# A change to a kernel

A Trainium2 kernel in Tile for eight cores. Each change is traced through the code before it is run; then its result is given, and at the end why.

## The inputs

From the reference program:

~~~python
kernel_name = 'mk_xattn_ffn_d1_seqx_r4_258176'
~~~

The reference program's inputs, by name, type and shape, before any split over the cores:

~~~text
x: bfloat16 [32, 100, 256]
ctx_1024: bfloat16 [32, 361, 256]
L0_xattn_Wq: bfloat16 [256, 256]
L0_xattn_bq: bfloat16 [256]
L0_xattn_Wk: bfloat16 [256, 256]
L0_xattn_bk: bfloat16 [256]
L0_xattn_Wv: bfloat16 [256, 256]
L0_xattn_bv: bfloat16 [256]
L0_xattn_gamma: bfloat16 [256]
L0_xattn_beta: bfloat16 [256]
L0_ffn_ln_g: bfloat16 [256]
L0_ffn_ln_b: bfloat16 [256]
L0_ffn_rW: bfloat16 [256, 8]
L0_ffn_rb: bfloat16 [8]
L0_ffn_W1: bfloat16 [8, 256, 512]
L0_ffn_b1: bfloat16 [8, 512]
L0_ffn_W2: bfloat16 [8, 512, 256]
L0_ffn_b2: bfloat16 [8, 256]
~~~

## The kernel

This version passes the check below.

~~~python
from concourse import mybir
import concourse.bass as bass
from concourse.libnrt import (
    PhysicalAddress,
    get_dma_mask_from_physical,
    logical_to_physical_core_id,
)
F = mybir.ActivationFunctionType
A = mybir.AluOpType
X = mybir.AxisListType.X
BF = mybir.dt.bfloat16
F32 = mybir.dt.float32
I32 = mybir.dt.int32
EPS = 1e-5
NB, SQ, SK, D, H, DH, E, HF = 4, 100, 361, 256, 16, 16, 8, 512
T = NB * SQ
KW = 368
CORES = ("core_a", "core_b", "hbm")
def input_shard_spec():
    return {"x": (CORES, None, None), "ctx_1024": (CORES, None, None)}
def rows(t):
    return t[:].flatten_outer_dims()
def to_rank0(arm):
    rank = arm.logical % 8
    dst = logical_to_physical_core_id(arm.logical - rank, arm.node_id_4 & 1, trn_type="TRN2")
    pa = PhysicalAddress.from_phys(dst)
    assert pa.rid == arm.pa.rid
    masks = []
    for r in range(1, 8):
        src = logical_to_physical_core_id(arm.logical - rank + r, arm.node_id_4 & 1, trn_type="TRN2")
        masks.append(get_dma_mask_from_physical(src, dst))
    incs = sum(bin(m).count("1") for m in masks)
    return rank, pa, masks[rank - 1] if rank else 0, incs
def kernel(tc, ins, outs):
    nc = tc.nc
    with (
        tc.sbuf_pool(name="const", bufs=1) as cp,
        tc.sbuf_pool(name="work", bufs=2) as wk,
        tc.psum_pool(name="ps_st", bufs=2) as ps_st,
        tc.psum_pool(name="ps_mm", bufs=3) as ps_mm,
        tc.psum_pool(name="ps_av", bufs=1) as ps_av,
        tc.manual_schedule(engines={mybir.EngineType.Pool, mybir.EngineType.PE, mybir.EngineType.DVE, mybir.EngineType.Activation, mybir.EngineType.SP}),
    ):
        fast_path(tc, nc, ins, outs, cp, wk, ps_st, ps_mm, ps_av)
def fast_path(tc, nc, ins, outs, cp, wk, ps_st, ps_mm, ps_av):
    x = cp.tile([128, NB, D], BF, name="x")
    xin = rows(ins["x"])
    for b in range(NB):
        n = 4 if b < NB - 1 else 3
        nc.sync.dma_start(out=x[0:32 * n, b, :], in_=bass.AP(tensor=xin.tensor, offset=b * SQ * D, ap=[[25 * D, n], [D, 32], [1, D]]))
    nc.scalar.dma_start(out=x[96:121, NB - 1, :], in_=xin[NB * SQ - 25:NB * SQ, :])
    nc.scalar.dma_start(out=x[121:128, NB - 1, :], in_=xin[0:7, :])
    wn = {}
    for n in ("k", "q", "v"):
        wn[n] = cp.tile([128, 2, D], BF, name="wn" + n)
        nc.scalar.dma_start(out=wn[n][:], in_=ins["L0_xattn_W" + n][:].rearrange("(c p) i -> p c i", p=128))
    cT = [cp.tile([128, 2, KW], BF, name=f"cT{b}") for b in range(NB)]
    starts = [0, SK, 2 * SK, NB * SK - KW]
    ctx = rows(ins["ctx_1024"])
    for b in range(NB):
        nc.sync.dma_start_transpose(out=cT[b][:], in_=ctx[starts[b]:starts[b] + KW, :])
    ones = cp.tile([128, 128], BF, name="ones")
    nc.gpsimd.memset(ones[:], 1.0)
    ident = cp.tile([128, 128], BF, name="ident")
    nc.gpsimd.affine_select(out=ident[:], in_=ones[:], pattern=[[-1, 128]], compare_op=A.is_equal, fill=0.0, base=0, channel_multiplier=1)
    sel = cp.tile([128, 4, 25], BF, name="sel")
    nc.gpsimd.tensor_copy(sel[:], ident[:].rearrange("p (g r) -> p g r", r=32)[:, :, 0:25])
    mh = cp.tile([128, 2 * NB], F32, name="mh")
    nc.gpsimd.memset(mh[:], -0.5)
    mi = cp.tile([128, 4], I32, name="mi")
    nc.gpsimd.iota(mi[:], pattern=[[-16, 4]], base=64, channel_multiplier=1)
    vr = cp.tile([38, 128], BF, name="vr")
    nc.scalar.dma_start(out=vr[32:34, :], in_=ins["L0_xattn_bq"][:].rearrange("(c p) -> c p", p=128))
    nc.scalar.dma_start(out=vr[34:36, :], in_=ins["L0_ffn_ln_g"][:].rearrange("(c p) -> c p", p=128))
    nc.scalar.dma_start(out=vr[36:38, :], in_=ins["L0_ffn_ln_b"][:].rearrange("(c p) -> c p", p=128))
    nc.scalar.dma_start(out=vr[0:32, :], in_=ins["L0_ffn_b1"][:].rearrange("e (c p) -> (e c) p", p=128))
    mi2 = cp.tile([128, 4], I32, name="mi2")
    nc.vector.tensor_scalar(mi2[:], mi[:], 63, None, A.bitwise_and)
    mask = cp.tile([128, 4], F32, name="mask")
    nc.vector.tensor_scalar(mask[:], mi2[:], 16.0, None, A.is_lt)
    mv1 = cp.tile([128, NB, 2], F32, name="mv1")
    rs1 = cp.tile([128, NB], F32, name="rs1")
    dec = cp.tile([128, NB, D], BF, name="dec")
    def ln1(lo, hi):
        for b in range(lo, hi):
            st = wk.tile([128, 6], F32, name="bst")
            nc.vector.bn_stats(st[:], x[:, b, :])
            nc.vector.bn_aggr(mv1[:, b, :], st[:])
        ve1 = wk.tile([128, NB], F32, name="ve1")
        nc.vector.tensor_scalar(ve1[:, lo:hi], mv1[:, lo:hi, 1], EPS, None, A.add)
        nc.gpsimd.tensor_tensor(rs1[:, lo:hi], ve1[:, lo:hi], mh[:, lo:hi], A.pow)
        for b in range(lo, hi):
            nc.vector.tensor_scalar(dec[:, b, :], x[:, b, :], mv1[:, b, 0:1], rs1[:, b:b + 1], A.subtract, A.mult)
    ln1(0, 1)
    bv = cp.tile([128, D], BF, name="bv")
    gam = cp.tile([128, D], BF, name="gam")
    bet = cp.tile([128, D], BF, name="bet")
    rb = cp.tile([SQ, E], BF, name="rb")
    for t, n in ((bv, "L0_xattn_bv"), (bet, "L0_xattn_beta"), (gam, "L0_xattn_gamma"), (rb, "L0_ffn_rb")):
        nc.sync.dma_start(out=t[:], in_=ins[n][:].partition_broadcast(t.shape[0]))
    rW = cp.tile([128, 2, E], BF, name="rW")
    nc.sync.dma_start(out=rW[:], in_=ins["L0_ffn_rW"][:].rearrange("(c p) e -> p c e", p=128))
    b2 = cp.tile([E, D], BF, name="b2")
    nc.sync.dma_start(out=b2[:], in_=ins["L0_ffn_b2"][:, :])
    w1 = [cp.tile([128, 4, 2, HF], BF, name=f"w1{h}") for h in range(2)]
    w2 = [cp.tile([128, 4, 4, D], BF, name=f"w2{h}") for h in range(2)]
    for h in range(2):
        es = slice(4 * h, 4 * h + 4)
        nc.sync.dma_start(out=w1[h][:], in_=ins["L0_ffn_W1"][es].rearrange("e (c p) f -> p e c f", p=128))
        nc.sync.dma_start(out=w2[h][:], in_=ins["L0_ffn_W2"][es].rearrange("e (c p) f -> p e c f", p=128))
    wT = {}
    def wtrans(n, eng):
        wT[n] = cp.tile([128, 2, D], BF, name="wT" + n)
        p = ps_mm.tile([128, 2, D], BF, name="mm")
        for i in range(2):
            for o in range(2):
                nc.tensor.transpose(p[:, i, 128 * o:128 * o + 128], wn[n][:, o, 128 * i:128 * i + 128], ident[:])
        eng(wT[n][:], p[:])
    wtrans("k", nc.scalar.copy)
    vps = ps_mm.tile([128, 38], BF, name="mm")
    nc.tensor.transpose(vps[:], vr[:], ident[0:38, 0:38])
    vT = cp.tile([128, 38], F32, name="vT")
    nc.vector.tensor_copy(vT[:], vps[:])
    b1c = lambda e, c: vT[:, 4 * e + c:4 * e + c + 1]
    bqc = lambda c: vT[:, 32 + c:33 + c]
    lgc = lambda c: vT[:, 34 + c:35 + c]
    lbc = lambda c: vT[:, 36 + c:37 + c]
    wtrans("q", nc.scalar.copy)
    kT = [cp.tile([128, 2, KW], BF, name=f"kT{b}") for b in range(NB)]
    va = [cp.tile([128, 3, H, 32], BF, name=f"va{b}") for b in range(NB)]
    for b in range(NB):
        nc.gpsimd.memset(va[b][:, :, :, DH:32], 0.0)
        nc.gpsimd.memset(va[b][:, :, :, DH:DH + 1], 1.0)
    unit = cp.tile([1, 4, 32], BF, name="unit")
    nc.gpsimd.memset(unit[:], 0.0)
    nc.gpsimd.memset(unit[:, :, DH:DH + 1], 1.0)
    NP = 8
    pts = [cp.tile([128, 3 * 800], BF, name=f"pt{i}") for i in range(NP)]
    io8 = cp.tile([SQ, E], F32, name="io8")
    io8i = cp.tile([SQ, E], I32, name="io8i")
    nc.gpsimd.iota(io8i[:], pattern=[[1, E]], base=0, channel_multiplier=0)
    nc.gpsimd.tensor_copy(io8[:], io8i[:])
    ee = cp.tile([SQ, NB], F32, name="ee")
    nc.gpsimd.memset(ee[:], 2.718281828459045)
    zz = cp.tile([E, 400], BF, name="zz")
    nc.gpsimd.memset(zz[:], 0.0)
    qm = [cp.tile([128, 2, 4, 100 * n], BF, name=f"qm{i}") for i, n in enumerate((1, 3))]
    def qproj(i):
        lo, hi = ((0, 1), (1, 4))[i]
        n = 100 * (hi - lo)
        dps = ps_mm.tile([128, 2, 512], BF, name="mm")
        for b in range(lo, hi):
            for c in range(2):
                nc.tensor.transpose(dps[:, c, (b - lo) * 128:(b - lo + 1) * 128], dec[:, b, 128 * c:128 * c + 128], ident[:])
        dT = cp.tile([128, 2, n], BF, name=f"dT{i}")
        for c in range(2):
            nc.vector.tensor_copy(dT[:, c, :].rearrange("p (g r) -> p g r", r=25), dps[:, c, 0:128 * (hi - lo)].rearrange("p (g r) -> p g r", r=32)[:, :, 0:25])
        for o in range(2):
            qps = ps_mm.tile([128, n], F32, name="mm")
            for c in range(2):
                nc.tensor.matmul(qps[:], wT["q"][:, c, 128 * o:128 * o + 128], dT[:, c, :], start=c == 0, stop=c == 1)
            qs = wk.tile([128, n], BF, name=f"qs{i}")
            nc.scalar.activation(qs[:], qps[:], F.Identity, bias=bqc(o))
            for m in range(4):
                nc.vector.tensor_scalar(qm[i][:, o, m, :], qs[:], mask[:, m:m + 1], None, A.mult)
    def qmask(b, r, o):
        return qm[0][r, o, :, :] if b == 0 else qm[1][r, o, :, (b - 1) * SQ:b * SQ]
    xb = cp.tile([128, NB, D], F32, name="xb")
    x1 = cp.tile([128, NB, D], F32, name="x1")
    mv2 = cp.tile([128, NB, 2], F32, name="mv2")
    mv3 = cp.tile([128, NB, 2], F32, name="mv3")
    rcd = cp.tile([128, NB, H], F32, name="rcd")
    s0 = cp.tile([128, NB, D], BF, name="s0")
    lg = cp.tile([SQ, NB, E], F32, name="lg")
    zT = [cp.tile([128, 2, 2 * SQ], BF, name=f"zT{g}") for g in range(2)]
    def kproj(b):
        for o in range(2):
            kps = ps_mm.tile([128, KW], F32, name="mm")
            for c in range(2):
                nc.tensor.matmul(kps[:], wT["k"][:, c, 128 * o:128 * o + 128], cT[b][:, c, :], start=c == 0, stop=c == 1)
            if b == 0:
                nc.scalar.copy(kT[b][:, o, :], kps[:])
            else:
                nc.vector.tensor_copy(kT[b][:, o, :], kps[:])
    def vproj(b):
        for c3 in range(3):
            vps = ps_mm.tile([128, D], F32, name="mm")
            for c in range(2):
                nc.tensor.matmul(vps[:], cT[b][:, c, 120 * c3:120 * c3 + 128], wT["v"][:, c, :], start=c == 0, stop=c == 1)
            nc.vector.tensor_tensor(va[b][:, c3, :, 0:DH], vps[:].rearrange("p (h d) -> p h d", h=H), bv[:].rearrange("p (h d) -> p h d", h=H), A.add)
        if b == NB - 1:
            nc.gpsimd.memset(va[b][0:KW - SK, 0, :, :], 0.0)
    def krows(b, c3):
        return 120 if c3 < 2 else (121 if b < NB - 1 else 128)
    def scores(b, o):
        pt = pts[(2 * b + o) % NP]
        for c3 in range(3):
            st = ps_st.tile([128, 2, 512], F32, name="st")
            for j in range(2):
                r = slice(64 * j, 64 * j + 64)
                nc.tensor.matmul(st[:, j, 0:400], kT[b][r, o, 120 * c3:120 * c3 + 128], qmask(b, r, o), start=True, stop=True)
            nc.scalar.activation(pt[:, 800 * c3:800 * c3 + 800].rearrange("p (j n) -> p j n", j=2), st[:, :, 0:400], F.Exp)
    def values(b, o, avp):
        pt = pts[(2 * b + o) % NP]
        if o == 0:
            nc.tensor.matmul(avp[:, 4 * SQ:512], unit[:].rearrange("p g c -> p (g c)"), ones[0:1, 0:512 - 4 * SQ], start=True, stop=True)
        for m in range(4):
            for c3 in range(3):
                k = krows(b, c3)
                for j in range(2):
                    g = 2 * o + j
                    c = 800 * c3 + 400 * j + 100 * m
                    nc.tensor.matmul(avp[32 * g:32 * g + 32, SQ * m:SQ * m + SQ], va[b][0:k, c3, 4 * g + m, :], pt[0:k, c:c + SQ], start=c3 == 0, stop=c3 == 2)
    def post(b):
        g, gb = divmod(b, 2)
        avp = avs[b]
        nc.gpsimd.tensor_tensor(xb[:, b, :], x[:, b, :], bet[:], A.add)
        tp = wk.tile([128, H, 32], F32, name="tp")
        nc.vector.transpose(out=tp[:], in_=avp[:].rearrange("p (r j) -> p j r", j=H))
        nc.vector.reciprocal(rcd[:, b, :], tp[:, :, DH])
        yield
        z = wk.tile([128, D], F32, name="z")
        nc.vector.tensor_tensor(z[:].rearrange("q (h d) -> q h d", h=H), tp[:, :, 0:DH], rcd[:, b, :].unsqueeze(2).to_broadcast([128, H, DH]), A.mult)
        r = wk.tile([128, D], F32, name="r")
        nc.vector.tensor_tensor(r[:], z[:], dec[:, b, :], A.add)
        st = wk.tile([128, 6], F32, name="bst")
        nc.vector.bn_stats(st[:], r[:])
        nc.vector.bn_aggr(mv2[:, b, :], st[:])
        ve = wk.tile([128, 1], F32, name="ve")
        nc.vector.tensor_scalar(ve[:], mv2[:, b, 1:2], EPS, None, A.add)
        rs = wk.tile([128, 1], F32, name="rs")
        nc.gpsimd.tensor_tensor(rs[:], ve[:], mh[:, 0:1], A.pow)
        yield
        n = wk.tile([128, D], F32, name="n")
        nc.vector.scalar_tensor_tensor(n[:], r[:], mv2[:, b, 0:1], gam[:], A.subtract, A.mult)
        nc.vector.scalar_tensor_tensor(x1[:, b, :], n[:], rs[:], xb[:, b, :], A.mult, A.add)
        yield
        st = wk.tile([128, 6], F32, name="bst")
        nc.vector.bn_stats(st[:], x1[:, b, :])
        nc.vector.bn_aggr(mv3[:, b, :], st[:])
        ve = wk.tile([128, 2], F32, name="ve3")
        nc.vector.tensor_scalar(ve[:, 0:1], mv3[:, b, 1:2], EPS, None, A.add)
        nc.vector.tensor_scalar(ve[:, 1:2], mv3[:, b, 1:2], 1.0 + EPS, EPS * EPS, A.mult, A.add)
        rs3 = wk.tile([128, 2], F32, name="rs3")
        nc.gpsimd.tensor_tensor(rs3[:], ve[:], mh[:, 0:2], A.pow)
        yield
        zn = wk.tile([128, D], BF, name="zn")
        nc.vector.tensor_scalar(zn[:], x1[:, b, :], mv3[:, b, 0:1], rs3[:, 1:2], A.subtract, A.mult)
        y = wk.tile([128, D], F32, name="y")
        nc.gpsimd.tensor_scalar(y[:], x1[:, b, :], mv3[:, b, 0:1], rs3[:, 0:1], A.subtract, A.mult)
        nc.gpsimd.tensor_tensor(s0[:, b, :], y[:], x1[:, b, :], A.add)
        yield
        zps = ps_mm.tile([128, 2, 128], BF, name="mm")
        for c in range(2):
            nc.tensor.transpose(zps[:, c, :], zn[:, 128 * c:128 * c + 128], ident[:])
        for c in range(2):
            nc.vector.tensor_scalar(zT[g][:, c, gb * SQ:(gb + 1) * SQ].rearrange("p (g r) -> p g r", r=25), zps[:, c, :].rearrange("p (g r) -> p g r", r=32)[:, :, 0:25], lgc(c), lbc(c), A.mult, A.add)
        yield
        lps = ps_mm.tile([SQ, E], F32, name="mm")
        for c in range(2):
            nc.tensor.matmul(lps[:], zT[g][:, c, gb * SQ:(gb + 1) * SQ], rW[:, c, :], start=c == 0, stop=c == 1)
        nc.vector.tensor_tensor(lg[:, b, :], lps[:], rb[:], A.add)
    wb = [cp.tile([128, 2, E, SQ], BF, name=f"wb{g}") for g in range(2)]
    wrT = [cp.tile([E, 2 * SQ], BF, name=f"wrT{g}") for g in range(2)]
    def route(g):
        bs = slice(2 * g, 2 * g + 2)
        m8 = wk.tile([SQ, 2, 8], F32, name="m8")
        ix = wk.tile([SQ, 2, 8], mybir.dt.uint32, name="ix")
        for i in range(2):
            nc.vector.max(m8[:, i, :], lg[:, 2 * g + i, :])
            nc.vector.max_index(ix[:, i, :], m8[:, i, :], lg[:, 2 * g + i, :])
        dl = wk.tile([SQ, 2], F32, name="dl")
        nc.vector.tensor_tensor(dl[:], m8[:, :, 1], m8[:, :, 0], A.subtract)
        e2 = wk.tile([SQ, 2], F32, name="e2")
        nc.gpsimd.tensor_tensor(e2[:], ee[:, 0:2], dl[:], A.pow)
        yield
        ixf = wk.tile([SQ, 2, 2], F32, name="ixf")
        nc.vector.tensor_copy(ixf[:], ix[:, :, 0:2])
        oh = wk.tile([SQ, 2, 2, E], F32, name="oh")
        for k in range(2):
            nc.vector.tensor_tensor(oh[:, k], io8[:].unsqueeze(1).to_broadcast([SQ, 2, E]), ixf[:, :, k:k + 1].to_broadcast([SQ, 2, E]), A.is_equal)
        dn = wk.tile([SQ, 2], F32, name="dn")
        nc.vector.tensor_scalar(dn[:], e2[:], 1.0, 1e-8, A.add, A.max)
        wt = wk.tile([SQ, 2, 2], F32, name="wt")
        nc.vector.reciprocal(wt[:, :, 0], dn[:])
        nc.vector.tensor_tensor(wt[:, :, 1], wt[:, :, 0], e2[:], A.mult)
        for k in range(2):
            nc.vector.tensor_tensor(oh[:, k], oh[:, k], wt[:, :, k:k + 1].to_broadcast([SQ, 2, E]), A.mult)
        wrt = wk.tile([SQ, 2, E], BF, name="wrt")
        nc.vector.tensor_tensor(wrt[:], oh[:, 0], oh[:, 1], A.add)
        yield
        wps = ps_mm.tile([E, 2, SQ], BF, name="mm")
        for i in range(2):
            nc.tensor.transpose(wps[:, i, :], wrt[:, i, :], ident[0:SQ, 0:SQ])
        nc.vector.tensor_copy(wrT[g][:], wps[:].rearrange("e b t -> e (b t)"))
        for i in range(2):
            yield
            for eh in range(2):
                wps = ps_mm.tile([128, 4, SQ], F32, name="mm")
                for e in range(4):
                    ex = 4 * eh + e
                    nc.tensor.matmul(wps[:, e, :], wrt[:, i, ex:ex + 1].to_broadcast([SQ, 128]), ident[0:SQ, 0:SQ], start=True, stop=True)
                (nc.scalar.copy if g == 0 else nc.vector.tensor_copy)(wb[g][:, i, 4 * eh:4 * eh + 4, :], wps[:])
    mine = [cp.tile([SQ, 2, D], BF, name=f"mine{g}") for g in range(2)]
    N = 2 * SQ
    def ffn(g):
        acc = ps_mm.tile([128, 2, N], F32, name="mm")
        nc.tensor.matmul(acc[:], zz[:, 0:128], zz[:], start=True, stop=False, skip_group_check=True)
        for o in range(2):
            nc.tensor.matmul(acc[:, o, :], b2[:, 128 * o:128 * o + 128], wrT[g][:], start=False, stop=False, skip_group_check=True)
        for e in range(E):
            yield
            hp = ps_st.tile([128, 2, 512], F32, name="st")
            hid = wk.tile([128, 4, N], BF, name="hid")
            for f in range(4):
                for c in range(2):
                    nc.tensor.matmul(hp[:, f // 2, N * (f % 2):N * (f % 2) + N], w1[e // 4][:, e % 4, c, 128 * f:128 * f + 128], zT[g][:, c, :], start=c == 0, stop=c == 1)
            for f in range(4):
                nc.scalar.activation(hid[:, f, :], hp[:, f // 2, N * (f % 2):N * (f % 2) + N], F.Gelu, bias=b1c(e, f))
            hw = wk.tile([128, 4, N], BF, name="hw")
            nc.vector.tensor_tensor(hw[:].rearrange("p f (b t) -> p f b t", b=2), hid[:].rearrange("p f (b t) -> p f b t", b=2), wb[g][:, :, e, :].unsqueeze(1).to_broadcast([128, 4, 2, SQ]), A.mult)
            for o in range(2):
                for f in range(4):
                    last = e == E - 1 and f == 3
                    nc.tensor.matmul(acc[:, o, :], w2[e // 4][:, e % 4, f, 128 * o:128 * o + 128], hw[:, f, :], start=False, stop=last, skip_group_check=True)
        yield
        oT = wk.tile([128, 2, N], BF, name="oT")
        nc.vector.tensor_copy(oT[:], acc[:])
        fps = ps_mm.tile([SQ, 2, D], F32, name="mm")
        for i in range(2):
            nc.tensor.matmul(fps[:, i, :], sel[:].rearrange("p g r -> p (g r)"), s0[:, 2 * g + i, :], start=True, stop=False)
            for o in range(2):
                nc.tensor.matmul(fps[:, i, 128 * o:128 * o + 128], oT[:, o, i * SQ:(i + 1) * SQ], ident[:], start=False, stop=o == 1)
        nc.vector.tensor_copy(mine[g][:], fps[:])
    every = [cp.tile([SQ, 8, 2 * D], BF, name=f"every{g}") for g in range(2)]
    out_v = outs[0][:].rearrange("(r g b) q d -> g q r b d", r=8, g=2)
    def exchange():
        with tc.collective(replica_groups=[list(range(8))], shared_outs=[e[:] for e in every], sems=2) as cc:
            for arm in tc.SwitchCoreId([mybir.EngineType.Pool, mybir.EngineType.SP], n=512):
                rank, pa, mask_, incs = to_rank0(arm)
                for g in range(2):
                    if rank:
                        cc.remote_dma(every[g][:, rank, :], mine[g][:].rearrange("q b d -> q (b d)"), remote_sem=cc.sems[g], pid=pa.pnc, routing_id=pa.rid, dma_engine_mask=mask_)
                    else:
                        nc.sync.dma_start(out=out_v[g][:, 0], in_=mine[g][:])
                if rank == 0:
                    cc.wait_entry_barrier(synchronizes=[])
                    for g in range(2):
                        cc.wait_inc(cc.sems[g], incs, acquire=[every[g][:, 1:8, :]])
                        for b in range(2):
                            nc.sync.dma_start(out=out_v[g][:, 1:8, b], in_=every[g][:, 1:8, b * D:(b + 1) * D])
    def run(*gens):
        for gen in gens:
            for _ in gen:
                pass
    def mix(main, side, every_=1):
        n = 0
        for _ in main:
            n += 1
            if n % every_ == 0:
                next(side, None)
    def chain2(gen):
        while True:
            for _ in range(3):
                next(gen, None)
            yield
    def chain(*gens):
        for gen in gens:
            yield from gen
            yield
    avs = {}
    def av(b):
        avs[b] = ps_av.tile([128, 512], F32, name="av")
        values(b, 0, avs[b])
        yield
        values(b, 1, avs[b])
        yield
    qproj(0)
    kproj(0)
    scores(0, 0)
    ln1(1, 4)
    scores(0, 1)
    kproj(1)
    qproj(1)
    wtrans("v", nc.vector.tensor_copy)
    scores(1, 0)
    vproj(0)
    run(av(0))
    scores(1, 1)
    kproj(2)
    vproj(1)
    scores(2, 0)
    p0 = post(0)
    next(p0)
    run(av(1))
    scores(2, 1)
    kproj(3)
    run(p0)
    scores(3, 0)
    vproj(2)
    scores(3, 1)
    vproj(3)
    run(post(1), route(0))
    rest = chain(av(2), post(2), av(3), post(3), route(1))
    mix(ffn(0), chain2(rest))
    run(rest)
    run(ffn(1))
    exchange()
~~~

## The check

Each version is built for the chip and then run in the instruction-level simulator with its race detector on. The run must end, and the outputs must be finite and agree with the reference within bounds. A version can fail by a data race, a semaphore race, a deadlock, NaN or inf, wrong values, a read of memory that it has not written, or a refusal by the build. The simulator fills memory that was never written with NaN and refuses most reads of bytes that still belong to an earlier tile. Tile gives a tile its slot at its first write; tiles of one tag take their slots in the order in which the code first writes them, while other ready work may be reordered; a deadlock over slots is found when the kernel is built.

## Change 1, to the kernel above

~~~diff
--- before.py
+++ after.py
@@ -155,14 +155,19 @@
         dT = cp.tile([128, 2, n], BF, name=f"dT{i}")
         for c in range(2):
             nc.vector.tensor_copy(dT[:, c, :].rearrange("p (g r) -> p g r", r=25), dps[:, c, 0:128 * (hi - lo)].rearrange("p (g r) -> p g r", r=32)[:, :, 0:25])
+        yield
         for o in range(2):
             qps = ps_mm.tile([128, n], F32, name="mm")
             for c in range(2):
                 nc.tensor.matmul(qps[:], wT["q"][:, c, 128 * o:128 * o + 128], dT[:, c, :], start=c == 0, stop=c == 1)
             qs = wk.tile([128, n], BF, name=f"qs{i}")
-            nc.scalar.activation(qs[:], qps[:], F.Identity, bias=bqc(o))
+            if i == 0:
+                nc.scalar.activation(qs[:], qps[:], F.Identity, bias=bqc(o))
+            else:
+                nc.vector.tensor_scalar(qs[:], qps[:], bqc(o), None, A.add)
             for m in range(4):
                 nc.vector.tensor_scalar(qm[i][:, o, m, :], qs[:], mask[:, m:m + 1], None, A.mult)
+            yield
     def qmask(b, r, o):
         return qm[0][r, o, :, :] if b == 0 else qm[1][r, o, :, (b - 1) * SQ:b * SQ]
     xb = cp.tile([128, NB, D], F32, name="xb")
@@ -182,28 +187,32 @@
                 nc.scalar.copy(kT[b][:, o, :], kps[:])
             else:
                 nc.vector.tensor_copy(kT[b][:, o, :], kps[:])
+            yield
     def vproj(b):
         for c3 in range(3):
             vps = ps_mm.tile([128, D], F32, name="mm")
             for c in range(2):
                 nc.tensor.matmul(vps[:], cT[b][:, c, 120 * c3:120 * c3 + 128], wT["v"][:, c, :], start=c == 0, stop=c == 1)
             nc.vector.tensor_tensor(va[b][:, c3, :, 0:DH], vps[:].rearrange("p (h d) -> p h d", h=H), bv[:].rearrange("p (h d) -> p h d", h=H), A.add)
-        if b == NB - 1:
-            nc.gpsimd.memset(va[b][0:KW - SK, 0, :, :], 0.0)
+            if c3 == 0 and b == NB - 1:
+                nc.gpsimd.memset(va[b][0:KW - SK, 0, :, :], 0.0)
+            yield
     def krows(b, c3):
         return 120 if c3 < 2 else (121 if b < NB - 1 else 128)
-    def scores(b, o):
-        pt = pts[(2 * b + o) % NP]
-        for c3 in range(3):
-            st = ps_st.tile([128, 2, 512], F32, name="st")
-            for j in range(2):
-                r = slice(64 * j, 64 * j + 64)
-                nc.tensor.matmul(st[:, j, 0:400], kT[b][r, o, 120 * c3:120 * c3 + 128], qmask(b, r, o), start=True, stop=True)
-            nc.scalar.activation(pt[:, 800 * c3:800 * c3 + 800].rearrange("p (j n) -> p j n", j=2), st[:, :, 0:400], F.Exp)
-    def values(b, o, avp):
-        pt = pts[(2 * b + o) % NP]
+    def score(i):
+        b, o, c3 = i // 6, i // 3 % 2, i % 3
+        pt = pts[2 * b + o]
+        st = ps_st.tile([128, 2, 512], F32, name="st")
+        for j in range(2):
+            r = slice(64 * j, 64 * j + 64)
+            nc.tensor.matmul(st[:, j, 0:400], kT[b][r, o, 120 * c3:120 * c3 + 128], qmask(b, r, o), start=True, stop=True)
+        nc.scalar.activation(pt[:, 800 * c3:800 * c3 + 800].rearrange("p (j n) -> p j n", j=2), st[:, :, 0:400], F.Exp)
+    avs = {}
+    def values(b, o):
         if o == 0:
-            nc.tensor.matmul(avp[:, 4 * SQ:512], unit[:].rearrange("p g c -> p (g c)"), ones[0:1, 0:512 - 4 * SQ], start=True, stop=True)
+            avs[b] = ps_av.tile([128, 512], F32, name="av")
+            nc.tensor.matmul(avs[b][:, 4 * SQ:512], unit[:].rearrange("p g c -> p (g c)"), ones[0:1, 0:512 - 4 * SQ], start=True, stop=True)
+        avp, pt = avs[b], pts[2 * b + o]
         for m in range(4):
             for c3 in range(3):
                 k = krows(b, c3)
@@ -211,6 +220,8 @@
                     g = 2 * o + j
                     c = 800 * c3 + 400 * j + 100 * m
                     nc.tensor.matmul(avp[32 * g:32 * g + 32, SQ * m:SQ * m + SQ], va[b][0:k, c3, 4 * g + m, :], pt[0:k, c:c + SQ], start=c3 == 0, stop=c3 == 2)
+            if m % 2:
+                yield
     def post(b):
         g, gb = divmod(b, 2)
         avp = avs[b]
@@ -303,29 +314,32 @@
                 (nc.scalar.copy if g == 0 else nc.vector.tensor_copy)(wb[g][:, i, 4 * eh:4 * eh + 4, :], wps[:])
     mine = [cp.tile([SQ, 2, D], BF, name=f"mine{g}") for g in range(2)]
     N = 2 * SQ
-    def ffn(g):
-        acc = ps_mm.tile([128, 2, N], F32, name="mm")
-        nc.tensor.matmul(acc[:], zz[:, 0:128], zz[:], start=True, stop=False, skip_group_check=True)
-        for o in range(2):
-            nc.tensor.matmul(acc[:, o, :], b2[:, 128 * o:128 * o + 128], wrT[g][:], start=False, stop=False, skip_group_check=True)
-        for e in range(E):
-            yield
-            hp = ps_st.tile([128, 2, 512], F32, name="st")
-            hid = wk.tile([128, 4, N], BF, name="hid")
-            for f in range(4):
-                for c in range(2):
-                    nc.tensor.matmul(hp[:, f // 2, N * (f % 2):N * (f % 2) + N], w1[e // 4][:, e % 4, c, 128 * f:128 * f + 128], zT[g][:, c, :], start=c == 0, stop=c == 1)
-            for f in range(4):
-                nc.scalar.activation(hid[:, f, :], hp[:, f // 2, N * (f % 2):N * (f % 2) + N], F.Gelu, bias=b1c(e, f))
-            hw = wk.tile([128, 4, N], BF, name="hw")
-            nc.vector.tensor_tensor(hw[:].rearrange("p f (b t) -> p f b t", b=2), hid[:].rearrange("p f (b t) -> p f b t", b=2), wb[g][:, :, e, :].unsqueeze(1).to_broadcast([128, 4, 2, SQ]), A.mult)
+    accs, hids = {}, {}
+    def up(k):
+        g, e = divmod(k, E)
+        hp = ps_st.tile([128, 2, 512], F32, name="st")
+        hid = wk.tile([128, 4, N], BF, name="hid")
+        for f in range(4):
+            for c in range(2):
+                nc.tensor.matmul(hp[:, f // 2, N * (f % 2):N * (f % 2) + N], w1[e // 4][:, e % 4, c, 128 * f:128 * f + 128], zT[g][:, c, :], start=c == 0, stop=c == 1)
+            nc.scalar.activation(hid[:, f, :], hp[:, f // 2, N * (f % 2):N * (f % 2) + N], F.Gelu, bias=b1c(e, f))
+        hids[k] = hid
+    def down(k):
+        g, e = divmod(k, E)
+        if e == 0:
+            accs[g] = ps_mm.tile([128, 2, N], F32, name="mm")
+            nc.tensor.matmul(accs[g][:], zz[:, 0:128], zz[:], start=True, stop=False, skip_group_check=True)
             for o in range(2):
-                for f in range(4):
-                    last = e == E - 1 and f == 3
-                    nc.tensor.matmul(acc[:, o, :], w2[e // 4][:, e % 4, f, 128 * o:128 * o + 128], hw[:, f, :], start=False, stop=last, skip_group_check=True)
-        yield
+                nc.tensor.matmul(accs[g][:, o, :], b2[:, 128 * o:128 * o + 128], wrT[g][:], start=False, stop=False, skip_group_check=True)
+        hw = wk.tile([128, 4, N], BF, name="hw")
+        nc.vector.tensor_tensor(hw[:].rearrange("p f (b t) -> p f b t", b=2), hids[k][:].rearrange("p f (b t) -> p f b t", b=2), wb[g][:, :, e, :].unsqueeze(1).to_broadcast([128, 4, 2, SQ]), A.mult)
+        for f in range(4):
+            for o in range(2):
+                nc.tensor.matmul(accs[g][:, o, :], w2[e // 4][:, e % 4, f, 128 * o:128 * o + 128], hw[:, f, :], start=False, stop=e == E - 1 and f == 3, skip_group_check=True)
+    def finish(g):
         oT = wk.tile([128, 2, N], BF, name="oT")
-        nc.vector.tensor_copy(oT[:], acc[:])
+        nc.vector.tensor_copy(oT[:], accs[g][:])
+        yield
         fps = ps_mm.tile([SQ, 2, D], F32, name="mm")
         for i in range(2):
             nc.tensor.matmul(fps[:, i, :], sel[:].rearrange("p g r -> p (g r)"), s0[:, 2 * g + i, :], start=True, stop=False)
@@ -353,56 +367,42 @@
         for gen in gens:
             for _ in gen:
                 pass
-    def mix(main, side, every_=1):
-        n = 0
-        for _ in main:
-            n += 1
-            if n % every_ == 0:
-                next(side, None)
-    def chain2(gen):
-        while True:
-            for _ in range(3):
-                next(gen, None)
-            yield
-    def chain(*gens):
-        for gen in gens:
-            yield from gen
-            yield
-    avs = {}
-    def av(b):
-        avs[b] = ps_av.tile([128, 512], F32, name="av")
-        values(b, 0, avs[b])
-        yield
-        values(b, 1, avs[b])
-        yield
-    qproj(0)
-    kproj(0)
-    scores(0, 0)
-    ln1(1, 4)
-    scores(0, 1)
-    kproj(1)
-    qproj(1)
-    wtrans("v", nc.vector.tensor_copy)
-    scores(1, 0)
-    vproj(0)
-    run(av(0))
-    scores(1, 1)
-    kproj(2)
-    vproj(1)
-    scores(2, 0)
-    p0 = post(0)
-    next(p0)
-    run(av(1))
-    scores(2, 1)
-    kproj(3)
-    run(p0)
-    scores(3, 0)
-    vproj(2)
-    scores(3, 1)
-    vproj(3)
-    run(post(1), route(0))
-    rest = chain(av(2), post(2), av(3), post(3), route(1))
-    mix(ffn(0), chain2(rest))
-    run(rest)
-    run(ffn(1))
+    def vtrans():
+        wtrans("v", nc.vector.tensor_copy)
+        ln1(1, 4)
+        yield
+    run(qproj(0), kproj(0))
+    side = [vtrans(), vproj(0), qproj(1), kproj(1), values(0, 0), vproj(1), values(0, 1), kproj(2), values(1, 0), vproj(2), values(1, 1),
+            kproj(3), values(2, 0), vproj(3), values(2, 1)]
+    counts = [1, 2, 2, 2, 2, 2, 2, 2, 2, 2, 2, 2, 2, 2, 2, 2, 2, 2, 2, 2, 2, 2, 2, 2]
+    units = (0 for gen in side for _ in gen)
+    chains = (0 for gen in (post(0), post(1)) for _ in gen)
+    for i in range(24):
+        score(i)
+        for _ in range(counts[i]):
+            next(units, None)
+        if i >= 11:
+            next(chains, None)
+    run(units)
+    up(0)
+    run(chains)
+    r0 = route(0)
+    next(r0)
+    up(1)
+    run(r0)
+    late = (0 for gen in (values(3, 0), post(2), values(3, 1), post(3), route(1)) for _ in gen)
+    for k in range(2 * E):
+        if k == E - 1:
+            run(late)
+        if 1 < k + 1 < 2 * E:
+            up(k + 1)
+        for _ in range(4):
+            next(late, None)
+        down(k)
+        if k == E:
+            f0 = finish(0)
+            next(f0)
+        if k == E + 1:
+            run(f0)
+    run(finish(1))
     exchange()
~~~

### Trace

1. The diff, in order.
 - `qproj`: yields after `dT` and after each `o`. For i=1 the bias add moves from Activation to DVE (`qps` PSUM in, `qs` bf16 SBUF out, scalar `bqc(o)` fp32).
 - `kproj`, `vproj`: a yield per `o` and per `c3`. The `va[3]` memset moves to just after c3=0.
 - `score(i)`: one chunk `(b, o, c3)` per call, tag `st` (2 slots), buffer `pts[2*b+o]`.
 - `values(b, o)`: allocates `avs[b]` itself, tag `av` (1 slot), and yields after m=1 and m=3.
 - `ffn` becomes `up`, `down` and `finish`: tags `st`, `mm`, `hid`, `hw`, `oT`.
 - The driver: one `units` stream, one `chains` stream from i=11, then the FFN loop fed by `late`.
 - `exchange` and its semaphores are untouched.

2. The `qproj` DVE form. `tensor_scalar(qs, qps, bqc(o), None, A.add)` has one PSUM tensor input, which the Trainium skill allows, and a [128,1] fp32 scalar in SBUF. `vT` is written before `qproj(1)` runs. Legal, closed.

3. The moved memset. `va[b][0:KW - SK, 0, :, :]` zeroes seven rows of chunk 0. The c3=0 add into the same chunk is traced just before it, and the later chunks write c3=1 and c3=2 only. The overlap is ordered by Tile's dependencies. Closed.

4. Yield counts of `side`: vtrans 1, vproj 3, qproj 3, kproj 2, values 2. Cumulative: vtrans 1; vproj(0) 2-4; qproj(1) 5-7; kproj(1) 8-9; values(0,0) 10-11; vproj(1) 12-14; values(0,1) 15-16; kproj(2) 17-18; values(1,0) 19-20; vproj(2) 21-23; values(1,1) 24-25; kproj(3) 26-27; values(2,0) 28-29; vproj(3) 30-32; values(2,1) 33-34. `counts` is 1 then 2 each, so after trip i, 1+2i units have been traced.

5. Do the scores have their operands? `score(6)` needs the o=0 halves of `qm[1]` (unit 6) and `kT[1]` (unit 8). After i=5, 11 units are traced. `score(12)` needs unit 17, and 23 are done after i=11. `score(18)` needs unit 26, and all 34 are done after i=17. Closed.

6. Do the values have their probabilities? Each half of `values` reads all three chunks through `for c3 in range(3)`, with columns `800 * c3 + ...`.
 - values(0,0), unit 10, trip 5: scores 0-2 done.
 - values(0,1), unit 15, trip 7: scores 3-5 done.
 - values(1,0), unit 19, trip 9: scores 6-8 done.
 - values(1,1), unit 24, trip 12: scores 9-11 done.
 - values(2,0), unit 28, trip 14: `score(14)` is traced just before. Done.
 - values(2,1), unit 33: trip 16 runs units 32 and 33. `score(16)` is o=1, c3=1. `score(17)`, which writes `pts[5][:, 1600:2400]`, is traced only in trip 17.
 Unit 33 therefore reads `pt[0:121, 1600:1800]` of `pts[5]` before anything writes it. `pts[5]` is used only for b=2, o=1, so no older contents serve. The later Exp becomes a write after that read, so no dependency reverses the pair. That is a read of memory that it has not written. This is a definite fault, provided the build gets that far.

7. Does the single `av` slot allow this order? `ps_av` has `bufs=1`. In the old driver `next(p0)` traced post(0)'s transpose of `avs[0]` before `run(av(1))`. Now `avs[1]` is first written in unit 19, trip 9, by PE: `nc.tensor.matmul(avs[b][:, 4 * SQ:512], ...)`. The last reader of `avs[0]`, `nc.vector.transpose(out=tp[:], in_=avp...)` in post(0), is first traced in trip 11 by `next(chains, None)`. The PE write needs the slot released, so it waits for that transpose.

8. What stands on DVE before the transpose? Trip 10 runs units 20 and 21, trip 11 runs units 22 and 23. Units 21-23 are vproj(2): PE matmuls into `vps`, then a DVE `tensor_tensor` into `va[2]`. In written order DVE must pass those adds to reach the transpose. The adds need PE matmuls that stand behind values(1,0) on PE. PE stands at values(1,0) waiting for the transpose. The cycle is: PE values(1,0) → DVE transpose → DVE vproj(2) add → PE vproj(2) matmul → PE values(1,0).

9. Could the scheduler lift the transpose or the vproj(2) matmuls past the blocked write? The transpose depends on values(0,1) alone, so data permits it. However, `tc.manual_schedule(engines={... Pool, PE, DVE, Activation, SP})` names all five engines, and the hand interleaving of the driver reads as the queue order. Taken as fixed order, step 8 is a closed cycle over a slot, which is found at build. The inside of `manual_schedule` is not printed, so this remains an inference from the name. If ready work is reordered, the cycle dissolves and step 6 decides.

10. The same slot later. `avs[2]` is first written in unit 28, trip 14. post(0) has six yields (trips 11-16), so post(1)'s transpose of `avs[1]` comes in trip 17. Units 30-32, vproj(3), put PE-fed DVE adds between them: a second cycle of the same shape. `avs[3]` in `late` is written just ahead of post(2)'s transpose of `avs[2]`. Nothing PE-fed sits on DVE between those two, so that one only waits.

11. The FFN. `up(0)` needs `zT[0]` of both batches. It is traced after `run(units)` but before `run(chains)`. Chains run in trips 11-23, 13 nexts. post(0) and post(1) have 12 yields, so the thirteenth next runs post(1) to its end, including `lg[:, 1, :]`. `zT[0]` is therefore written before `up(0)`. Closed.

12. `down(0)` reads `wb[0]` and `wrT[0]`, written by `run(r0)`. `accs[1]` is written at k=8 while `accs[0]` awaits `finish(0)`. Tag `mm` has three slots, so both fit. `up(8)` runs at k=7 after `run(late)`, so `zT[1]` and `wb[1]` are complete. `hid` has two slots: `up(k+1)` is written while `hids[k]` is live, which is two. `finish(0)` copies `accs[0]` after down(8) and completes at k=9. Closed.

13. Weighing. Two faults stand. The slot cycle on `av` (steps 7, 8 and 10) would be met first, at build, if each engine keeps its written order. The unwritten third chunk of `pts[5]` (step 6) holds under any order but shows only in simulation. A pass is nearly excluded. The forecast is a deadlock over the single `av` slot, with a read of unwritten memory as the alternative if the scheduler frees it.

Verdict before the run: it deadlocks (chance of passing: 3 in 100).

### Result

The version deadlocked.

~~~text
concourse.bass_interp.DeadlockException: Deadlock detected!
Tile av_465 (needed by I-466, InstMatmult from kernel.py::214) is waiting for a slot of tag 'av' (without tag= or offset=, a tile's tag is its name) of pool 'ps_av' (bufs=1); all of that tag's slots are held by av_379.
If the tiles on a line above must be live at the same time, raise bufs= for their tag or give some of them another tag.
Core 0, ins I-467, InstMatmult from kernel.py::222 deadlocked waiting for instruction I-466, InstMatmult from kernel.py::214 to start in instruction I-467
Core 0, ins I-468, InstMatmult from kernel.py::222 deadlocked waiting for instruction I-467, InstMatmult from kernel.py::222 to start in instruction I-468
Core 0, ins I-468, InstMatmult from kernel.py::222 deadlocked waiting for instruction I-466, InstMatmult from kernel.py::214 to start in instruction I-468
Core 0, ins I-469, InstMatmult from kernel.py::222 deadlocked waiting for instruction I-468, InstMatmult from kernel.py::222 to start in instruction I-469
Core 0, ins I-471, InstMatmult from kernel.py::222 deadlocked waiting for instruction I-466, InstMatmult from kernels/tile_own_5
~~~

## Trying a fix

Steps 7 and 8 found it: `av_465` is `avs[1]`, needed by I-466 in `values(1, 0)`; `av_379` is `avs[0]`. The repair must trace each transpose before the next first write: `i >= 11` is late, `counts[14]` early. Step 6's unwritten chunk needs mending too.

~~~diff
--- before.py
+++ after.py
@@ -375,5 +375,5 @@
     side = [vtrans(), vproj(0), qproj(1), kproj(1), values(0, 0), vproj(1), values(0, 1), kproj(2), values(1, 0), vproj(2), values(1, 1),
             kproj(3), values(2, 0), vproj(3), values(2, 1)]
-    counts = [1, 2, 2, 2, 2, 2, 2, 2, 2, 2, 2, 2, 2, 2, 2, 2, 2, 2, 2, 2, 2, 2, 2, 2]
+    counts = [1, 2, 2, 2, 2, 2, 2, 2, 2, 2, 2, 2, 2, 2, 0, 2, 2, 2, 2, 2, 2, 2, 2, 2]
     units = (0 for gen in side for _ in gen)
     chains = (0 for gen in (post(0), post(1)) for _ in gen)
@@ -382,5 +382,5 @@
         for _ in range(counts[i]):
             next(units, None)
-        if i >= 11:
+        if i >= 8:
             next(chains, None)
     run(units)
~~~

Unit 16 and the first chain step fall in trip 8, before unit 19 in trip 9. The seventh chain step transposes `avs[1]` in trip 14; unit 28 moves to trip 15. Unit 33 moves to trip 17, after `score(17)`. Unit 27 still precedes `score(18)`, and all 34 units finish in trip 18. `avs[3]` still precedes `post(2)`'s transpose, with no PE-fed DVE work between. The remaining risk is an unseen fault in the FFN order. Chance of passing: 88 in 100.

The patched version passed the check.

The run confirms that the two patched lines together let the build and the check through; neither was tested alone, nor run on a chip. By the recount they remove both cycles, and put unit 33 after `score(17)`. Trip 14 loses its units beside `score(14)`. "must trace each transpose before the next first write" is too wide: `avs[3]` is still written first. The transpose could instead be traced at the end of `values(b, 1)`; by itself that would leave unit 33 ahead of `score(17)`.

## Why change 1 failed

The rule is that a slot stays held until the old tile's last reader has run. With `bufs=1` under a manual schedule that names the writer's and the reader's engines, as here, the next tile's first write stops its engine until then, so nothing that the reader needs, or that stands before it on its engine, may need work queued behind that write. The old driver kept to this with `next(p0)` before `run(av(1))`. The half of the cycle on DVE comes from the code, since the printed message names none of it.

On a chip. The build stops while the instructions are being ordered, so no program exists and nothing reaches a chip.

The trace in hindsight. Steps 7 and 8 decided it, and their unit and trip numbers recount correctly. Step 6 is short in one figure: "reads `pt[0:121, 1600:1800]`" leaves out j=1, which adds columns 2000 to 2200.

Step 9 rested on a guess from the name `manual_schedule`; the deadlock agrees with a kept order. Its "depends on values(0,1) alone" is loose: the transpose reads the whole of `avs[0]`, so it also needs what `values(0, 0)` wrote, which stands earlier on PE and changes nothing.

The second cycle of step 10 also recounts: unit 28 in trip 14, the transpose of `avs[1]` in trip 17. It was not run by itself. The patched version keeps the late order in which `avs[3]` is written ahead of the transpose of `avs[2]`, and it passed, which agrees with step 10 that this one only waits.

The unwritten chunk of `pts[5]` in step 6 was not run either, as the build stopped first. The patched version lacks it: the 0 in `counts` moves unit 33 to trip 17, after `score(17)`.

To carry over. When a change interleaves generators under a manual schedule, check for every single-slot tag that the last read of the old tile is traced before the first write of the next, or that nothing the reader needs, and nothing between them on the reader's engine, needs work queued behind that write.
